# A change to a kernel

A Trainium2 kernel in raw Bass. Each change is traced through the code before it is run; then its result is given, and at the end why.

## The inputs

From the reference program:

~~~python
kernel_name = 'mk_decoder_preln_d1_seqx_r8_1fac6d'
~~~

The reference program's inputs, by name, type and shape:

~~~text
x: float32 [4, 512, 128]
ctx_1024: float32 [4, 77, 128]
L0_attn_Wq: float32 [128, 128]
L0_attn_Wk: float32 [128, 128]
L0_attn_Wv: float32 [128, 128]
L0_attn_Wo: float32 [128, 128]
L0_attn_bo: float32 [128]
L0_attn_w: float32 [16]
L0_attn_v: float32 [16]
L0_xattn_Wk: float32 [128, 128]
L0_xattn_Wv: float32 [128, 128]
L0_xattn_bv: float32 [128]
L0_xattn_Wq: float32 [128, 128]
L0_xattn_bq: float32 [128]
L0_xattn_Wo: float32 [128, 128]
L0_xattn_bo: float32 [128]
L0_ffn_ln_scale: float32 [128]
L0_ffn_ln_bias: float32 [128]
L0_ffn_attn_w: float32 [128, 128]
L0_ffn_attn_b: float32 [128]
L0_ffn_gate_w: float32 [8, 128]
L0_ffn_w1: float32 [8, 128, 512]
L0_ffn_b1: float32 [8, 512]
L0_ffn_w2: float32 [8, 512, 128]
L0_ffn_b2: float32 [8, 128]
L0_ffn_next_w: float32 [128, 128]
L0_ffn_next_b: float32 [128]
~~~

## The kernel

This version passes the check below. Parts that the changes do not touch are left out, as marked.

~~~python
from contextlib import ExitStack
import concourse.bass as bass
from concourse import mybir
ALU = mybir.AluOpType
ACT = mybir.ActivationFunctionType
AX = mybir.AxisListType
F32 = mybir.dt.float32
BF16 = mybir.dt.bfloat16
P = 128
LN_EPS = 1e-5
Q_PART = (0, 0, 1, 0, 2, 1)
K_PART = (0, 1, 0, 2, 0, 1)
SLOTS = len(Q_PART)
ROW_B1, ROW_B2, ROW_XBQ, ROW_LN_SCALE, ROW_LN_BIAS, ROW_ATTN_B, VEC_ROWS = 0, 32, 40, 41, 42, 43, 44
def decoder_kernel(nc, x, ctx_1024, L0_attn_Wq, L0_attn_Wk, L0_attn_Wv, L0_attn_Wo, L0_attn_bo, L0_attn_w,
                   L0_attn_v, L0_xattn_Wk, L0_xattn_Wv, L0_xattn_bv, L0_xattn_Wq, L0_xattn_bq, L0_xattn_Wo,
                   L0_xattn_bo, L0_ffn_ln_scale, L0_ffn_ln_bias, L0_ffn_attn_w, L0_ffn_attn_b, L0_ffn_w1,
                   L0_ffn_b1, L0_ffn_w2, L0_ffn_b2, L0_ffn_next_w, L0_ffn_next_b, out):
    B, N, D = x.shape
    H = L0_attn_w.shape[0]
    HD = D // H
    CL = ctx_1024.shape[1]
    E, _, FF = L0_ffn_w1.shape
    QT = N // P
    T = B * QT
    FC = FF // P
    HG = 4
    G = H // HG
    UNITS = G * QT
    STEPS = UNITS * HG
    VW = HD + 1
    MB = T // E
    STRIP = N + P
    PAIRS = E // QT
    BATCH_OF = [m * PAIRS + p for p in range(PAIRS) for m in range(MB)]
    ZS = 8
    SCORE_SCALE = 1.0 / float(HD) ** 0.5
    X_SCALE = 1.0 / float(D) ** 0.5
    FRONT = ("stats", "norm", "turn", "q", "k", "v", "parts")
    SIDE = ("vectors", "weights", "weights2", "context", "xkeys", "xvalues")
    STAGES = ("context", "context_turn", "attn_out", "xnorm", "xnorm_turn", "xquery", "xscore", "xprob_turn", "xcontext",
              "xout", "flat", "fnorm", "fnorm_turn", "xattn")
    SPARE = 7
    assert D == P and T % E == 0 and HG * 32 == P and PAIRS * MB == B and MB == 2
    with ExitStack() as ctx:
        def sb(name, shape, dt=F32):
            return ctx.enter_context(nc.sbuf_tensor(name, shape, dt))
        def sem(name):
            return ctx.enter_context(nc.semaphore(name))
        strip_dram = nc.dram_tensor("strip_scratch", [H, STRIP], F32, kind="Internal").ap()
        stack_dram = nc.dram_tensor("stack_scratch", [B, 2, H, SLOTS, HD, N], BF16, kind="Internal").ap()
        bank = ctx.enter_context(nc.psum_tensor("bank", [P, 8, 512], F32))
        ident = sb("ident", [P, P])
        res = sb("res", [P, T, D])
        norm = sb("norm", [P, T, D])
        flat = sb("flat", [P, T, D])
        featA = sb("featA", [P, B, N])
        featB = sb("featB", [P, B, N])
        xat = sb("xat", [P, B, N])
        stats = sb("stats", [P, QT, 6])
        mv = sb("mv", [P, T, 2])
        rstd = sb("rstd", [P, T])
        mhalf = sb("mhalf", [P, QT])
        parts = sb("parts", [P, B, 2, 3, N], BF16)
        q_stack = sb("q_stack", [P, H // 2, N], BF16)
        k_stack = sb("k_stack", [P, H // 2, N], BF16)
        gate = sb("gate", [P, H, N])
        zbuf = sb("zbuf", [P, ZS, N])
        probT = sb("probT", [P, 2 * HG, N])
        v_all = sb("v_all", [P, B, QT, H, VW])
        v_cur = sb("v_cur", [P, QT, H, VW])
        rowmax = sb("rowmax", [P, ZS])
        o_sb = sb("o_sb", [P, 2, P])
        ctx_sum = sb("ctx_sum", [P, T, H, VW])
        ctx_rec = sb("ctx_rec", [P, T, H])
        wq = sb("wq", [P, D])
        wk = sb("wk", [P, D])
        wv = sb("wv", [P, D])
        wo = sb("wo", [P, D])
        wT = sb("wT", [P, 6, D])
        XWK, XWV, XWQ, XWO, FAW, FNW = range(6)
# ... lines 82 to 84 left out
        bv_b = sb("bv_b", [P, D])
# ... lines 86 to 98 left out
        dist = xat[0:H, 0, :]
        strip = xat[0:H, 1:3, :].rearrange("h a n -> h (a n)")[:, 0:STRIP]
        xprob = featB
        xprobT = featA[0:CL, :, :]
        w2 = parts[:, :, :, :, :].rearrange("p b k r n -> p (b k r n)").bitcast(F32)[:, 0:E * FC * D].rearrange(
            "p (e c d) -> p e c d", e=E, c=FC)
        hid = gate[:, 0:4, :].rearrange("p a (c n) -> p (a c) n", c=2)
        eo = gate[:, 4:5, :].rearrange("p a (c n) -> p (a c) n", c=2)
        pre = gate[:, 5:6, :].rearrange("p a (c n) -> p (a c) n", c=2)
        act_out = gate[:, 6:7, :].rearrange("p a (c n) -> p (a c) n", c=2)
        y_out = gate[:, 7:8, :].rearrange("p a (c n) -> p (a c) n", c=2)
        ld_x = [sem(f"ld_x{b}") for b in range(B)]
        ld_hw, ld_proj, ld_vec, ld_raw, ld_bc, ld_ctx, ld_wo, ld_ffn = (
            sem(n) for n in ("ld_hw", "ld_proj", "ld_vec", "ld_raw", "ld_bc", "ld_ctx", "ld_wo", "ld_ffn"))
        pool_step, dve_step, act_step = sem("pool_step"), sem("dve_step"), sem("act_step")
        ident_ready, dist_ready, e_ready, strip_ready = (
            sem(n) for n in ("ident_ready", "dist_ready", "e_ready", "strip_ready"))
        negw_ready = sem("negw_ready")
        strip_written, gate_loaded = sem("strip_written"), sem("gate_loaded")
        ln_stats, ln_rstd, ln_done = ([sem(f"{n}{k}") for k in range(4)] for n in ("ln_stats", "ln_rstd", "ln_done"))
        xnT_psum, xnT_ready = sem("xnT_psum"), sem("xnT_ready")
        qk_psum, qk_hi, qk_res, qk_mid, qk_lo = (
            sem(n) for n in ("qk_psum", "qk_hi", "qk_res", "qk_mid", "qk_lo"))
        v_psum, v_ready = sem("v_psum"), sem("v_ready")
        side_psum, side_ready = sem("side_psum"), sem("side_ready")
        biased = sem("biased")
        stack_written = sem("stack_written")
        stack_loaded = [sem(f"stack_loaded{g}") for g in range(G)]
        v_copied, o_zero = sem("v_copied"), sem("o_zero")
        AHEAD = 5
        score_ready, rectified, gated, shifted_even, shifted_odd, turned, exped, masked, pv_done, o_copied, o_turned, ctx_saved = (
            sem(n) for n in ("score_ready", "rectified", "gated", "shifted_even", "shifted_odd", "turned", "exped", "masked", "pv_done",
                             "o_copied", "o_turned", "ctx_saved"))
        d_psum = {name: sem(f"psum_{name}") for name in STAGES}
        d_out = {name: sem(f"out_{name}") for name in STAGES}
        dve_passed, pool_passed = sem("dve_passed"), sem("pool_passed")
        xmax_ready = sem("xmax_ready")
        up_psum, hid_ready, down_psum, eo_ready, next_psum, pre_ready, act_ready, y_ready = (
            sem(n) for n in ("up_psum", "hid_ready", "down_psum", "eo_ready", "next_psum", "pre_ready",
                             "act_ready", "y_ready"))
        y_stored = [sem("y_stored0"), sem("y_stored1")]
        x_v = x.rearrange("b (q p) d -> b p q d", p=P)
        out_v = out.rearrange("b (q p) d -> q p b d", p=P)
        res_v = res[:, :, :].rearrange("p (b q) d -> p b q d", q=QT)
        def steps():
            for s in range(STEPS):
                u = s // HG
                yield s, u, u // QT, u % QT, (u // QT) * HG + s % HG
        def wait_batch(eng, signal, b, per_batch, k):
            if isinstance(b, int) and b * per_batch + k <= 0:
                return
            eng.wait_ge(signal, b * per_batch + k)
        def hold(eng, passed):
            eng.sem_inc(passed, 1)
        ACT_DELAY, DVE_DELAY, POOL_DELAY = -1, 1, 2
        def front_bank(name, b):
            return SPARE if b else {"turn": 3, "q": 4, "k": 5, "v": SPARE}[name]
        def stage_banks(b):
            return (bank[:, SPARE, :], bank[:, SPARE, :]) if b < B - 1 else (bank[:, 0, :], bank[:, 1, :])
        def spread(items, first, every):
            return [(first + int(i * every), item) for i, item in enumerate(items)]
        BESIDE = {
            0: spread([(name, b) for b in range(1, B) for name in FRONT] + [(name, None) for name in SIDE]
                      + [("bias", b) for b in range(B)], 1, 1.9),
            B - 1: spread([(name, b) for name in STAGES for b in range(B - 1)], 6, 1.35),
        }
        def beside(b, s, delay):
            if isinstance(b, int):
                for at, item in BESIDE.get(b, []):
                    if min(max(at + delay, 0), STEPS - 1) == s:
                        yield item
        def after_attention():
            tick = 0
            for i, name in enumerate(STAGES):
                yield "stage", name
                if i % 3 == 2 and tick < QT:
                    yield "tick", tick
                    tick += 1
            while tick < E + 3:
                yield "tick", tick
                tick += 1
        block = ctx.enter_context(nc.Block())
        @block.sync
        def _(sp):
            sp.dma_start(res[:, 0:QT, :], x_v[BATCH_OF[0]]).then_inc(ld_x[0], 16)
            sp.dma_start(hw[:, 0:1], L0_attn_w.rearrange("(h o) -> h o", o=1)).then_inc(ld_hw, 16)
            sp.dma_start(hw[:, 1:2], L0_attn_v.rearrange("(h o) -> h o", o=1)).then_inc(ld_hw, 16)
            for dst, src in ((wq, L0_attn_Wq), (wk, L0_attn_Wk), (wv, L0_attn_Wv)):
                sp.dma_start(dst[:, :], src).then_inc(ld_proj, 16)
            for b in range(1, B):
                sp.dma_start(res[:, b * QT:(b + 1) * QT, :], x_v[BATCH_OF[b]]).then_inc(ld_x[b], 16)
            sp.dma_start(vecs[ROW_B1:ROW_B1 + E * FC, :],
                         L0_ffn_b1.rearrange("e (c p) -> (e c) p", p=P)).then_inc(ld_vec, 16)
            sp.dma_start(vecs[ROW_B2:ROW_B2 + E, :], L0_ffn_b2).then_inc(ld_vec, 16)
            for row, src in ((ROW_XBQ, L0_xattn_bq), (ROW_LN_SCALE, L0_ffn_ln_scale),
                             (ROW_LN_BIAS, L0_ffn_ln_bias), (ROW_ATTN_B, L0_ffn_attn_b)):
                sp.dma_start(vecs[row:row + 1, :], src.rearrange("(o d) -> o d", o=1)).then_inc(ld_vec, 16)
            for i, src in enumerate((L0_xattn_Wk, L0_xattn_Wv, L0_xattn_Wq, L0_xattn_Wo, L0_ffn_attn_w,
                                     L0_ffn_next_w)):
                sp.dma_start(raw_w[:, i, :], src).then_inc(ld_raw, 16)
            for b in range(B):
                sp.dma_start(ctx_in[:, b, :], ctx_1024[BATCH_OF[b]]).then_inc(ld_ctx, 16)
            for dst, src in ((bo_b, L0_attn_bo), (bv_b, L0_xattn_bv), (xbo_b, L0_xattn_bo),
                             (nb_b, L0_ffn_next_b)):
                sp.dma_start(dst[:, :], bass.AP(tensor=src.tensor, offset=0, ap=[[0, P], [1, D]])
                             ).then_inc(ld_bc, 16)
            sp.dma_start(wo[:, :], L0_attn_Wo).then_inc(ld_wo, 16)
            sp.wait_ge(strip_ready, 1)
            sp.dma_start(strip_dram, strip).then_inc(strip_written, 16)
            sp.wait_ge(strip_written, 16)
            for g in range(G):
                sp.dma_start(gate[:, g * HG:(g + 1) * HG, :],
                             bass.AP(tensor=strip_dram.tensor, offset=g * HG * STRIP,
                                     ap=[[1, P], [STRIP, HG], [1, N]])).then_inc(gate_loaded, 16)
            def stack_batch(b, first):
                sp.wait_ge(qk_lo, b * 2 + 2)
                for qk, plan in ((0, Q_PART), (1, K_PART)):
                    for slot, part in enumerate(plan):
                        sp.dma_start(stack_dram[b, qk, :, slot, :, :], parts[:, b, qk, part, :]
                                     ).then_inc(stack_written, 16)
                sp.wait_ge(stack_written, b * (32 * SLOTS) + 32 * SLOTS)
                for g in range(G):
                    if not first:
                        sp.wait_ge(score_ready, b * STEPS - STEPS + (g + 1) * QT * HG)
                    for qk, dst in ((0, q_stack), (1, k_stack)):
                        for i in range(2):
                            h0 = g * HG + i
                            sp.dma_start(dst[64 * i:64 * i + SLOTS * HD, 2 * g:2 * g + 2, :],
                                         stack_dram[b, qk, h0:h0 + 3:2, :, :, :].rearrange("h s d t -> (s d) h t")
                                         ).then_inc(stack_loaded[g], 16)
            stack_batch(0, True)
            with sp.Fori(1, B) as b:
                stack_batch(b, False)
            sp.dma_start(w1[:, :, :], L0_ffn_w1.rearrange("e d f -> d e f")).then_inc(ld_ffn, 16)
            sp.dma_start(w2[:, :, :, :], L0_ffn_w2.rearrange("e (c p) d -> p e c d", p=P)).then_inc(ld_ffn, 16)
            for e in range(E):
                sp.wait_ge(y_ready, e + 1)
                sp.dma_start(out_v[e % QT, :, e // QT:B:PAIRS, :], y_out[:, e % 2, :].rearrange("p (m d) -> p m d", d=D)
                             ).then_inc(y_stored[e % 2], 16)
            for i in range(2):
                sp.wait_ge(y_stored[i], 16 * (E // 2))
        @block.gpsimd
        def _(pool):
            pool.memset(ident[:, :], 0.0).then_inc(pool_step, 1)
            pool.memset(mhalf[:, :], -0.5)
            pool.iota(dist, pattern=[[1, N]], base=0, channel_multiplier=0,
                      allow_small_or_imprecise_dtypes=True).then_inc(dist_ready, 1)
            pool.wait_ge(pool_step, 1)
            pool.affine_select(out=ident[:, :], in_=ident[:, :], compare_op=ALU.not_equal, fill=1.0, base=0,
                               pattern=[[-1, P]], channel_multiplier=1).then_inc(ident_ready, 1)
            steps_done = [1]
            def layer_norm_rstd(k, b):
                ts = slice(b * QT, (b + 1) * QT)
                pool.wait_ge(ln_stats[k], b + 1)
                pool.tensor_scalar(rstd[:, ts], mv[:, ts, 1], LN_EPS, 1.0, ALU.add, ALU.mult
                                   ).then_inc(pool_step, 1)
                steps_done[0] += 1
                pool.wait_ge(pool_step, steps_done[0])
                pool.tensor_tensor(rstd[:, ts], rstd[:, ts], mhalf[:, :], ALU.pow).then_inc(ln_rstd[k], 1)
            def low_part(i):
                b, qk = i // 2, i % 2
                pool.wait_ge(qk_mid, i + 1)
                pool.tensor_tensor(parts[:, b, qk, 2, :], residue[:, i % 2, :], parts[:, b, qk, 1, :],
                                   ALU.subtract).then_inc(qk_lo, 1)
            def front(name, b):
                if name == "stats":
                    layer_norm_rstd(0, b)
                elif name == "v":
                    low_part(2 * b)
                elif name == "parts":
                    low_part(2 * b + 1)
                elif name == "bias":
                    if b == 0:
                        pool.wait_ge(ld_bc, 64)
                    pool.wait_ge(ln_done[0], b + 1)
                    for t in range(b * QT, (b + 1) * QT):
                        pool.tensor_tensor(res[:, t, :], res[:, t, :], bo_b[:, :], ALU.add).then_inc(biased, 1)
            def stage(name, b):
                if name == "attn_out":
                    layer_norm_rstd(1, b)
                elif name == "xnorm_turn":
                    pool.wait_ge(ln_done[1], b + 1)
                    for t in range(b * QT, (b + 1) * QT):
                        pool.tensor_tensor(res[:, t, :], res[:, t, :], xbo_b[:, :], ALU.add).then_inc(biased, 1)
                elif name == "xout":
                    layer_norm_rstd(2, b)
                elif name == "flat":
                    layer_norm_rstd(3, b)
            for name in FRONT:
                front(name, 0)
            def mask(b, u):
                if isinstance(b, int) and b * UNITS + u < 0:
                    return
                qt = u % QT
                wait_batch(pool, exped, b, STEPS, HG * (u + 1))
                hold(pool, pool_passed)
                diag = probT[:, (u % 2) * HG:(u % 2) * HG + HG, qt * P:(qt + 1) * P]
                pool.affine_select(out=diag, in_=diag, compare_op=ALU.is_ge, fill=0.0, base=0,
                                   pattern=[[0, HG], [1, P]], channel_multiplier=-1).then_inc(masked, 1)
            def batch(b):
                for s, u, g, qt, h in steps():
                    n = (qt + 1) * P
                    if s % (QT * HG) == 0:
                        pool.wait_ge(v_ready, b + 1)
                        wait_batch(pool, pv_done, b, UNITS, (g + 1) * QT - UNITS)
                        hs = slice(g * HG, (g + 1) * HG)
                        pool.tensor_copy(v_cur[:, :, hs, :].rearrange("p k h w -> p k (h w)"),
                                         v_all[:, b, :, hs, :].rearrange("p k h w -> p k (h w)")
                                         ).then_inc(v_copied, 1)
                    if s % 2 == 1:
                        pool.wait_ge(gated, b * STEPS + s + 1)
                        hold(pool, pool_passed)
                        pool.tensor_scalar(zbuf[:, s % ZS, 0:n], zbuf[:, s % ZS, 0:n], -1.0,
                                           rowmax[:, s % ZS:s % ZS + 1], ALU.mult, ALU.add
                                           ).then_inc(shifted_odd, 1)
                    if s % HG == 1:
                        mask(b, u - 1)
                    for name, slot in beside(b, s, POOL_DELAY):
                        (front if b == 0 else stage)(name, slot)
            batch(0)
            with pool.Fori(1, B - 1) as b:
                batch(b)
            batch(B - 1)
# ... lines 322 to 326 left out
        def _(act):
            def o_copy(b, u):
                if isinstance(b, int) and b * UNITS + u < 0:
                    return
                wait_batch(act, pv_done, b, UNITS, u + 1)
                wait_batch(act, o_turned, b, UNITS, u - 1)
                nc.scalar.copy(o_sb[:, u % 2, :], bank[:, 6, 0:P]).then_inc(o_copied, 1)
            def ctx_save(b, u):
                if isinstance(b, int) and b * UNITS + u < 0:
                    return
                tile = b * QT + u % QT if u >= 0 else b * QT - QT + u % QT
                g = u % UNITS // QT
                wait_batch(act, o_turned, b, UNITS, u + 1)
                nc.scalar.copy(ctx_sum[:, tile, g * HG:(g + 1) * HG, :],
                               bank[:, 6, P:2 * P].rearrange("p (h w) -> p h w", w=32)[:, :, 0:VW]
                               ).then_inc(ctx_saved, 1)
# ... lines 343 to 348 left out
            def high(i):
                act.wait_ge(qk_psum, i + 1)
                nc.scalar.copy(parts[:, i // 2, i % 2, 0, :], bank[:, front_bank(("q", "k")[i % 2], i // 2), :]
                               ).then_inc(qk_hi, 1)
            def mid(i):
                act.wait_ge(qk_res, i + 1)
                nc.scalar.copy(parts[:, i // 2, i % 2, 1, :], residue[:, i % 2, :]).then_inc(qk_mid, 1)
            def front(name, b):
                if name == "turn":
                    act.wait_ge(xnT_psum, b + 1)
                    nc.scalar.copy(featA[:, b, :], bank[:, front_bank("turn", b), :]).then_inc(xnT_ready, 1)
                elif name == "q":
                    high(2 * b)
                elif name == "k":
                    high(2 * b + 1)
                    mid(2 * b)
                elif name == "v":
                    mid(2 * b + 1)
                elif name in SIDE[:5]:
                    n = SIDE.index(name)
                    dst, cols = ((vecT[:, :], VEC_ROWS), (wT[:, 0:4, :].rearrange("p a d -> p (a d)"), 4 * D),
                                 (wT[:, 4:6, :].rearrange("p a d -> p (a d)"), 2 * D),
                                 (ctxT[:, :, :].rearrange("p b s -> p (b s)"), B * CL),
                                 (kpT[:, :, :].rearrange("p b s -> p (b s)"), B * CL))[n]
                    act.wait_ge(side_psum, n + 1)
                    nc.scalar.copy(dst, bank[:, SPARE, 0:cols]).then_inc(side_ready, 1)
            def stage(name, b):
                low, high = stage_banks(b)
# ... lines 377 to 402 left out
            def rectify(b, s):
                n = (s // HG % QT + 1) * P
                act.wait_ge(score_ready, b * STEPS + s + 1)
                nc.scalar.activation(bank[:, s % 4, 0:n], bank[:, s % 4, 0:n], ACT.Relu).then_inc(rectified, 1)
            def batch(b, last_batch):
                for s, u, g, qt, h in steps():
                    n = (qt + 1) * P
                    if s % 2 == 0:
                        if s + AHEAD < STEPS:
                            rectify(b, s + AHEAD)
                        elif not last_batch:
                            rectify(b + 1, s + AHEAD - STEPS)
                    act.wait_ge(turned, b * STEPS + s + 1)
                    if s % HG == 0:
                        wait_batch(act, pv_done, b, UNITS, u - 1)
                    nc.scalar.activation(probT[:, (u % 2) * HG + s % HG, 0:n], bank[:, 4 + s % 2, 0:n],
                                         ACT.Exp, scale=-1.0 if s % 2 else 1.0).then_inc(exped, 1)
                    if s % HG == 2:
                        o_copy(b, u - 1)
                    if s % HG == 0:
                        ctx_save(b, u - 2)
                    for name, slot in beside(b, s, ACT_DELAY):
                        (front if b == 0 else stage)(name, slot)
            for s in range(1, AHEAD, 2):
                rectify(0, s)
            batch(0, False)
            with act.Fori(1, B - 1) as b:
                batch(b, False)
            batch(B - 1, True)
            ctx_save(B, -2)
            o_copy(B, -1)
# ... lines 434 to 455 left out
        def _(dve):
            chain = [0]
            def link(ins):
                chain[0] += 1
                ins.then_inc(dve_step, 1)
                dve.wait_ge(dve_step, chain[0])
            def layer_norm_stats(k, b):
                for q in range(QT):
                    last = dve.bn_stats(stats[:, q, :], res[:, b * QT + q, :] if k < 3 else flat[:, b * QT + q, :])
                link(last)
                for q in range(QT):
                    last = dve.bn_aggr(mv[:, b * QT + q, :], stats[:, q, :])
                last.then_inc(ln_stats[k], 1)
                dve.wait_ge(ln_stats[k], b + 1)
            def layer_norm_apply(k, b):
                src, dst = (res, norm) if k < 2 else (res, flat) if k == 2 else (flat, norm)
                dve.wait_ge(ln_rstd[k], b + 1)
                for q in range(QT):
                    t = b * QT + q
                    last = dve.tensor_scalar(dst[:, t, :], src[:, t, :], mv[:, t, 0:1], rstd[:, t:t + 1],
                                             ALU.subtract, ALU.mult)
                last.then_inc(ln_done[k], 1)
            dve.memset(strip[:, 0:P - 1], 0.0)
            dve.memset(strip[:, STRIP - 1:STRIP], 0.0)
            dve.memset(v_all[:, :, :, :, HD:VW].rearrange("p b k h w -> p (b k h w)"), 1.0)
            dve.memset(bank[:, 6, 0:P], 0.0).then_inc(o_zero, 1)
            dve.wait_ge(ld_hw, 32)
# ... lines 483 to 489 left out
            link(dve.reciprocal(dist, dist))
            dve.tensor_scalar(strip[:, P - 1:P - 1 + N], dist, hw[:, 4:5], None, ALU.mult).then_inc(strip_ready, 1)
            def front(name, b):
                if name == "stats":
                    dve.wait_ge(ld_x[b], 16)
                    layer_norm_stats(0, b)
                elif name == "norm":
                    layer_norm_apply(0, b)
                elif name in ("q", "k"):
                    i = 2 * b + (name == "k")
                    dve.wait_ge(qk_hi, i + 1)
                    if i >= 2:
                        dve.wait_ge(qk_lo, i - 1)
                    dve.tensor_tensor(residue[:, i % 2, :], bank[:, front_bank(name, b), :],
                                      parts[:, b, i % 2, 0, :], ALU.subtract).then_inc(qk_res, 1)
                elif name == "v":
                    dve.wait_ge(v_psum, b + 1)
                    dve.tensor_copy(v_all[:, b, :, :, 0:HD].rearrange("p k h w -> p (k h) w"),
                                    bank[:, front_bank(name, b), :].rearrange("p (k h w) -> p (k h) w", h=H, w=HD)
                                    ).then_inc(v_ready, 1)
                elif name == "xvalues":
                    dve.wait_ge(side_psum, 6)
                    dve.tensor_tensor(vp[:, :, :], bank[0:CL, SPARE, :].rearrange("p (b d) -> p b d", d=D),
                                      bv_b[0:CL, :].rearrange("p (o d) -> p o d", o=1).to_broadcast([CL, B, D]),
                                      ALU.add).then_inc(side_ready, 1)
            def stage(name, b):
                ts = slice(b * QT, (b + 1) * QT)
                low, high = stage_banks(b)
                if name == "context":
                    dve.wait_ge(ctx_saved, (b + 1) * UNITS)
                    link(dve.reciprocal(ctx_rec[:, ts, :], ctx_sum[:, ts, :, HD]))
                    dve.tensor_tensor(norm[:, ts, :].rearrange("p t (h w) -> p (t h) w", w=HD),
                                      ctx_sum[:, ts, :, 0:HD].rearrange("p t h w -> p (t h) w"),
                                      ctx_rec[:, ts, :].rearrange("p t (h o) -> p (t h) o", o=1
                                                                  ).to_broadcast([P, QT * H, HD]),
                                      ALU.mult).then_inc(d_out[name], 1)
                elif name == "attn_out":
                    dve.wait_ge(d_psum[name], b + 1)
# ... lines 528 to 547 left out
                    for q in range(QT):
                        t = b * QT + q
                        last = dve.scalar_tensor_tensor(out=res[:, t, :], in0=high[:, q * P:(q + 1) * P],
                                                        scalar=xrec[:, t:t + 1], in1=res[:, t, :],
                                                        op0=ALU.mult, op1=ALU.add)
                    link(last)
                    layer_norm_stats(2, b)
                elif name == "flat":
                    layer_norm_apply(2, b)
                    dve.wait_ge(ln_done[2], b + 1)
                    layer_norm_stats(3, b)
                elif name == "fnorm":
                    layer_norm_apply(3, b)
            for name in FRONT[2:]:
                front(name, 0)
            dve.wait_ge(gate_loaded, 16 * G)
            def shift(b, s):
                n = (s // HG % QT + 1) * P
                wait_batch(dve, gated, b, STEPS, s + 1)
                dve.tensor_scalar(zbuf[:, s % ZS, 0:n], zbuf[:, s % ZS, 0:n], 0.0, rowmax[:, s % ZS:s % ZS + 1],
                                  ALU.max, ALU.subtract).then_inc(shifted_even, 1)
            def batch(b):
                for s, u, g, qt, h in steps():
                    n = (qt + 1) * P
                    wait_batch(dve, turned, b, STEPS, s - ZS + 1)
                    if s % 2 == 1:
                        dve.wait_ge(rectified, b * (STEPS // 2) + s // 2 + 1)
                    else:
                        dve.wait_ge(score_ready, b * STEPS + s + 1)
                    hold(dve, dve_passed)
                    dve.tensor_tensor_reduce(zbuf[:, s % ZS, 0:n], bank[:, s % 4, 0:n],
                                             gate[:, h, 0:n][:, ::-1], 1.0, 0.0, ALU.mult, ALU.max,
                                             rowmax[:, s % ZS:s % ZS + 1]).then_inc(gated, 1)
                    if s % 2 == 1:
                        shift(b, s - 1)
                    for name, slot in beside(b, s, DVE_DELAY):
                        (front if b == 0 else stage)(name, slot)
            batch(0)
            with dve.Fori(1, B - 1) as b:
                batch(b)
            batch(B - 1)
            def tick(i):
                if 2 <= i < E + 2:
# ... lines 591 to 594 left out
                    dve.tensor_tensor(pre[:, f % 2, :].rearrange("p (m d) -> p m d", d=D),
                                      bank[:, 7, 0:MB * D].rearrange("p (m d) -> p m d", d=D),
                                      nb_b[:, :].rearrange("p (o d) -> p o d", o=1).to_broadcast([P, MB, D]),
                                      ALU.add).then_inc(pre_ready, 1)
                if i >= 3:
# ... lines 600 to 614 left out
            for what, which in after_attention():
                if what == "stage":
                    stage(which, B - 1)
                else:
                    tick(which)
        @block.tensor
        def _(pe):
            mm, turn = nc.tensor.matmul, nc.tensor.transpose
            pe.wait_ge(ident_ready, 1)
            pe.wait_ge(ld_proj, 48)
            def front(name, b):
                if name == "turn":
                    pe.wait_ge(ln_done[0], b + 1)
                    if b:
                        pe.wait_ge(v_ready, b)
                    for q in range(QT):
                        last = turn(bank[:, front_bank(name, b), q * P:(q + 1) * P], norm[:, b * QT + q, :],
                                    ident[:, :])
                    last.then_inc(xnT_psum, 1)
                elif name in ("q", "k"):
                    pe.wait_ge(xnT_ready, b + 1)
                    if b and name == "k":
                        pe.wait_ge(qk_res, 2 * b + 1)
                    mm(bank[:, front_bank(name, b), :], (wq if name == "q" else wk)[:, :], featA[:, b, :],
                       start=True, stop=True).then_inc(qk_psum, 1)
                elif name == "v":
                    if b:
                        pe.wait_ge(qk_res, 2 * b + 2)
                    for q in range(QT):
                        last = mm(bank[:, front_bank(name, b), q * P:(q + 1) * P],
                                  featA[:, b, q * P:(q + 1) * P], wv[:, :], start=True, stop=True)
                    last.then_inc(v_psum, 1)
                elif name in SIDE:
                    n = SIDE.index(name)
                    if n:
                        pe.wait_ge(side_ready, n)
                    if name == "vectors":
                        pe.wait_ge(v_ready, B)
                        pe.wait_ge(ld_vec, 96)
                        last = turn(bank[:, SPARE, 0:VEC_ROWS], vecs[:, :], ident[0:VEC_ROWS, 0:VEC_ROWS])
                    elif name == "weights":
                        pe.wait_ge(ld_raw, 96)
                        for i in range(4):
                            last = turn(bank[:, SPARE, i * P:(i + 1) * P], raw_w[:, i, :], ident[:, :])
                    elif name == "weights2":
                        for i in range(2):
                            last = turn(bank[:, SPARE, i * P:(i + 1) * P], raw_w[:, 4 + i, :], ident[:, :])
                    elif name == "context":
                        pe.wait_ge(ld_ctx, 16 * B)
                        for i in range(B):
                            last = turn(bank[:, SPARE, i * CL:(i + 1) * CL], ctx_in[:, i, :], ident[0:CL, 0:CL])
                    elif name == "xkeys":
                        last = mm(bank[:, SPARE, 0:B * CL], wT[:, XWK, :],
                                  ctxT[:, :, :].rearrange("p b s -> p (b s)"), start=True, stop=True)
                    elif name == "xvalues":
                        for i in range(B):
                            last = mm(bank[0:CL, SPARE, i * P:(i + 1) * P], ctxT[:, i, :], wT[:, XWV, :],
                                      start=True, stop=True)
                    last.then_inc(side_psum, 1)
            read_out = dict(d_out, attn_out=ln_stats[1], xout=ln_stats[2])
            bank_user = [None]
            def stage(name, b):
# ... lines 677 to 689 left out
                elif name == "attn_out":
# ... lines 691 to 693 left out
                    for cols, t in tiles:
                        last = mm(high[:, cols], featA[:, b, cols], wo[:, :], start=True, stop=True)
                elif name == "xquery":
                    pe.wait_ge(d_out["xnorm_turn"], b + 1)
                    last = mm(high, wT[:, XWQ, :], featA[:, b, :], start=True, stop=True)
                elif name == "xscore":
                    pe.wait_ge(d_out["xquery"], b + 1)
                    for cols, t in tiles:
                        last = mm(low[:, cols.start:cols.start + CL], featB[:, b, cols], kpT[:, b, :],
                                  start=True, stop=True)
                elif name == "xprob_turn":
                    pe.wait_ge(d_out["xscore"], b + 1)
                    for cols, t in tiles:
                        last = turn(high[0:CL, cols], xprob[:, b, cols.start:cols.start + CL], ident[:, :])
                elif name == "xcontext":
                    pe.wait_ge(d_out["xprob_turn"], b + 1)
                    last = mm(low, vp[:, b, :], xprobT[:, b, :], start=True, stop=True)
                elif name == "xout":
                    pe.wait_ge(d_out["xcontext"], b + 1)
                    for cols, t in tiles:
                        last = mm(high[:, cols], featA[:, b, cols], wT[:, XWO, :], start=True, stop=True)
                elif name == "xattn":
                    pe.wait_ge(d_out["fnorm_turn"], b + 1)
                    mm(high, wT[:, FAW, :], featB[:, b, :], start=True, stop=False, skip_group_check=True)
                    for cols, t in tiles:
                        last = mm(high[:, cols], flat[:, t, :], ident[:, :], start=False,
                                  stop=(t % QT == QT - 1), skip_group_check=True)
                last.then_inc(d_psum[name], 1)
            for name in FRONT:
                front(name, 0)
            pe.wait_ge(o_zero, 1)
            plan = list(steps())
            LAG = 2
            def scores(b, s):
                _, u, g, qt, h = plan[s]
                n, i, j = (qt + 1) * P, h % 2, h // 2
                if s % (QT * HG) == 0:
                    pe.wait_ge(stack_loaded[g], b * 64 + 64)
                wait_batch(pe, gated, b, STEPS, s - 3)
                r = slice(64 * i, 64 * i + SLOTS * HD)
                mm(bank[:, s % 4, 0:n], q_stack[r, j, qt * P:(qt + 1) * P], k_stack[r, j, 0:n],
                   start=True, stop=True).then_inc(score_ready, 1)
            def turn_step(b, s):
                if isinstance(b, int) and b * STEPS + s < 0:
                    return
                qt = s // HG % QT
                wait_batch(pe, shifted_odd if s % 2 else shifted_even, b, STEPS // 2, s // 2 + 1)
                wait_batch(pe, exped, b, STEPS, s - 1)
                for k in range(qt + 1):
                    last = turn(bank[:, 4 + s % 2, k * P:(k + 1) * P], zbuf[:, s % ZS, k * P:(k + 1) * P],
                                ident[:, :])
                last.then_inc(turned, 1)
            def values(b, u):
                if isinstance(b, int) and b * UNITS + u < 0:
                    return
                g, qt = u % UNITS // QT, u % QT
                wait_batch(pe, masked, b, UNITS, u + 1)
                wait_batch(pe, ctx_saved, b, UNITS, u)
                if qt == 0:
                    wait_batch(pe, v_copied, b, G, g + 1)
                for k in range(qt + 1):
                    for i in range(HG):
                        last = mm(bank[32 * i:32 * i + VW, 6, 0:P], v_cur[:, k, g * HG + i, :],
                                  probT[:, (u % 2) * HG + i, k * P:(k + 1) * P],
                                  start=(k == 0), stop=(k == qt))
                last.then_inc(pv_done, 1)
            def turn_context(b, u):
                if isinstance(b, int) and b * UNITS + u < 0:
                    return
                wait_batch(pe, o_copied, b, UNITS, u + 1)
                turn(bank[:, 6, P:2 * P], o_sb[:, u % 2, :], ident[:, :]).then_inc(o_turned, 1)
            def batch(b, last_batch):
                for s in range(STEPS):
                    if s + 3 < STEPS:
                        scores(b, s + 3)
                    elif not last_batch:
                        scores(b + 1, s + 3 - STEPS)
                    turn_step(b, s - LAG)
                    if s % HG == 0:
                        values(b, s // HG - 2)
                    if s % HG == 2:
                        turn_context(b, s // HG - 2)
                    for name, slot in beside(b, s, 0):
                        (front if b == 0 else stage)(name, slot)
            for s in range(3):
                scores(0, s)
            batch(0, False)
            with pe.Fori(1, B - 1) as b:
                batch(b, False)
            batch(B - 1, True)
            for s in range(-LAG, 0):
                turn_step(B, s)
# ... lines 786 to 789 left out
            def tick(i):
                if i < E:
# ... lines 792 to 795 left out
                    for c in range(FC):
                        if i >= 1 and c % 2 == 0:
                            pe.wait_ge(hid_ready, (i - 1) * FC + c + 2)
                        mm(bank[:, 4 + c // 2, (c % 2) * MB * P:(c % 2 + 1) * MB * P], w1[:, i, c * P:(c + 1) * P],
                           xat[:, p * MB:(p + 1) * MB, q * P:(q + 1) * P], start=True, stop=True
                           ).then_inc(up_psum, 1)
                if 2 <= i < E + 2:
# ... lines 803 to 806 left out
                    for m in range(MB):
                        last = mm(bank[:, 7, m * P:(m + 1) * P], eo[:, f % 2, m * P:(m + 1) * P],
                                  wT[:, FNW, :], start=True, stop=True)
                    last.then_inc(next_psum, 1)
                if 1 <= i < E + 1:
# ... lines 812 to 814 left out
                    for c in range(FC):
                        pe.wait_ge(hid_ready, f * FC + c + 1)
                        last = mm(bank[:, 6, 0:MB * P], w2[:, f, c, :], hid[:, (f % 2) * FC + c, :],
                                  start=(c == 0), stop=(c == FC - 1))
                    last.then_inc(down_psum, 1)
# ... lines 820 to 824 left out
_INS = ['x', 'ctx_1024', 'L0_attn_Wq', 'L0_attn_Wk', 'L0_attn_Wv', 'L0_attn_Wo', 'L0_attn_bo', 'L0_attn_w',
# ... lines 826 to 828 left out
def kernel(**inputs):
    import numpy as _np
    import concourse.bacc as _bacc
    from concourse import mybir as _mybir
    from concourse.bass_utils import run_bass_kernel_spmd as _run
    nc = _bacc.Bacc("TRN2", target_bir_lowering=False, num_devices=1)
    arrays, args = {}, []
    for name in _INS:
        a = _np.ascontiguousarray(inputs[name])
        arrays[f"in_{name}"] = a
        args.append(nc.dram_tensor(f"in_{name}", a.shape, _mybir.dt.from_np(a.dtype), kind="ExternalInput").ap())
    shape = tuple(inputs["x"].shape)
    args.append(nc.dram_tensor("out_x", shape, _mybir.dt.float32, kind="ExternalOutput").ap())
# ... lines 842 to 845 left out
~~~

## The check

Each version is built for the chip and then run in the instruction-level simulator with its race detector on. The run must end, and the outputs must be finite and agree with the reference within bounds. A version can fail by a data race, a semaphore race, a deadlock, NaN or inf, wrong values, a read of memory that it has not written, or a refusal by the build. The simulator fills memory that was never written with NaN and refuses most reads of bytes that still belong to an earlier tile.

## Change 1, to the kernel above

~~~diff
--- before.py
+++ after.py
@@ -8,8 +8,8 @@
 BF16 = mybir.dt.bfloat16
 P = 128
 LN_EPS = 1e-5
-Q_PART = (0, 0, 1, 0, 2, 1)
-K_PART = (0, 1, 0, 2, 0, 1)
+Q_PART = (0, 0, 0, 1, 1, 2)
+K_PART = (0, 1, 2, 0, 1, 0)
 SLOTS = len(Q_PART)
 ROW_B1, ROW_B2, ROW_XBQ, ROW_LN_SCALE, ROW_LN_BIAS, ROW_ATTN_B, VEC_ROWS = 0, 32, 40, 41, 42, 43, 44
 def decoder_kernel(nc, x, ctx_1024, L0_attn_Wq, L0_attn_Wk, L0_attn_Wv, L0_attn_Wo, L0_attn_bo, L0_attn_w,
@@ -48,7 +48,7 @@
         def sem(name):
             return ctx.enter_context(nc.semaphore(name))
         strip_dram = nc.dram_tensor("strip_scratch", [H, STRIP], F32, kind="Internal").ap()
-        stack_dram = nc.dram_tensor("stack_scratch", [B, 2, H, SLOTS, HD, N], BF16, kind="Internal").ap()
+        stack_dram = nc.dram_tensor("stack_scratch", [B, 2, H, HD, SLOTS, N], BF16, kind="Internal").ap()
         bank = ctx.enter_context(nc.psum_tensor("bank", [P, 8, 512], F32))
         ident = sb("ident", [P, P])
         res = sb("res", [P, T, D])
@@ -62,8 +62,7 @@
         rstd = sb("rstd", [P, T])
         mhalf = sb("mhalf", [P, QT])
         parts = sb("parts", [P, B, 2, 3, N], BF16)
-        q_stack = sb("q_stack", [P, H // 2, N], BF16)
-        k_stack = sb("k_stack", [P, H // 2, N], BF16)
+        qk_stack = sb("qk_stack", [P, 2, H // 2, N], BF16)
         gate = sb("gate", [P, H, N])
         zbuf = sb("zbuf", [P, ZS, N])
         probT = sb("probT", [P, 2 * HG, N])
@@ -114,7 +113,8 @@
         ident_ready, dist_ready, e_ready, strip_ready = (
             sem(n) for n in ("ident_ready", "dist_ready", "e_ready", "strip_ready"))
         negw_ready = sem("negw_ready")
-        strip_written, gate_loaded = sem("strip_written"), sem("gate_loaded")
+        strip_written = sem("strip_written")
+        gate_loaded = [sem(f"gate_loaded{g}") for g in range(G)]
         ln_stats, ln_rstd, ln_done = ([sem(f"{n}{k}") for k in range(4)] for n in ("ln_stats", "ln_rstd", "ln_done"))
         xnT_psum, xnT_ready = sem("xnT_psum"), sem("xnT_ready")
         qk_psum, qk_hi, qk_res, qk_mid, qk_lo = (
@@ -187,6 +187,36 @@
                 sp.dma_start(dst[:, :], src).then_inc(ld_proj, 16)
             for b in range(1, B):
                 sp.dma_start(res[:, b * QT:(b + 1) * QT, :], x_v[BATCH_OF[b]]).then_inc(ld_x[b], 16)
+            def write_stack(b):
+                sp.wait_ge(qk_lo, b * 2 + 2)
+                for slot, run in ((0, 3), (3, 2), (5, 1)):
+                    q_part, k_part = Q_PART[slot], K_PART[slot]
+                    sp.dma_start(stack_dram[b, 0, :, :, slot:slot + run, :].rearrange("h d s t -> (h d) s t"),
+                                 parts[:, b, 0, q_part:q_part + 1, :].to_broadcast([P, run, N])
+                                 ).then_inc(stack_written, 16)
+                    sp.dma_start(stack_dram[b, 1, :, :, slot:slot + run, :].rearrange("h d s t -> (h d) s t"),
+                                 parts[:, b, 1, k_part:k_part + run, :]).then_inc(stack_written, 16)
+                sp.wait_ge(stack_written, b * 96 + 96)
+            def read_stack(b, g):
+                for i in range(2):
+                    h0 = g * HG + i
+                    for qk in range(2):
+                        sp.dma_start(qk_stack[64 * i:64 * i + SLOTS * HD, qk, 2 * g:2 * g + 2, :],
+                                     stack_dram[b, qk, h0:h0 + 3:2, :, :, :].rearrange("h d s t -> (d s) h t")
+                                     ).then_inc(stack_loaded[g], 16)
+            sp.wait_ge(strip_ready, 1)
+            sp.dma_start(strip_dram, strip).then_inc(strip_written, 16)
+            sp.wait_ge(strip_written, 16)
+            def read_gate(g):
+                sp.dma_start(gate[:, g * HG:(g + 1) * HG, :],
+                             bass.AP(tensor=strip_dram.tensor, offset=g * HG * STRIP,
+                                     ap=[[1, P], [STRIP, HG], [1, N]])).then_inc(gate_loaded[g], 16)
+            read_gate(0)
+            write_stack(0)
+            for g in range(G):
+                if g:
+                    read_gate(g)
+                read_stack(0, g)
             sp.dma_start(vecs[ROW_B1:ROW_B1 + E * FC, :],
                          L0_ffn_b1.rearrange("e (c p) -> (e c) p", p=P)).then_inc(ld_vec, 16)
             sp.dma_start(vecs[ROW_B2:ROW_B2 + E, :], L0_ffn_b2).then_inc(ld_vec, 16)
@@ -203,32 +233,11 @@
                 sp.dma_start(dst[:, :], bass.AP(tensor=src.tensor, offset=0, ap=[[0, P], [1, D]])
                              ).then_inc(ld_bc, 16)
             sp.dma_start(wo[:, :], L0_attn_Wo).then_inc(ld_wo, 16)
-            sp.wait_ge(strip_ready, 1)
-            sp.dma_start(strip_dram, strip).then_inc(strip_written, 16)
-            sp.wait_ge(strip_written, 16)
-            for g in range(G):
-                sp.dma_start(gate[:, g * HG:(g + 1) * HG, :],
-                             bass.AP(tensor=strip_dram.tensor, offset=g * HG * STRIP,
-                                     ap=[[1, P], [STRIP, HG], [1, N]])).then_inc(gate_loaded, 16)
-            def stack_batch(b, first):
-                sp.wait_ge(qk_lo, b * 2 + 2)
-                for qk, plan in ((0, Q_PART), (1, K_PART)):
-                    for slot, part in enumerate(plan):
-                        sp.dma_start(stack_dram[b, qk, :, slot, :, :], parts[:, b, qk, part, :]
-                                     ).then_inc(stack_written, 16)
-                sp.wait_ge(stack_written, b * (32 * SLOTS) + 32 * SLOTS)
+            with sp.Fori(1, B) as b:
+                write_stack(b)
                 for g in range(G):
-                    if not first:
-                        sp.wait_ge(score_ready, b * STEPS - STEPS + (g + 1) * QT * HG)
-                    for qk, dst in ((0, q_stack), (1, k_stack)):
-                        for i in range(2):
-                            h0 = g * HG + i
-                            sp.dma_start(dst[64 * i:64 * i + SLOTS * HD, 2 * g:2 * g + 2, :],
-                                         stack_dram[b, qk, h0:h0 + 3:2, :, :, :].rearrange("h s d t -> (s d) h t")
-                                         ).then_inc(stack_loaded[g], 16)
-            stack_batch(0, True)
-            with sp.Fori(1, B) as b:
-                stack_batch(b, False)
+                    sp.wait_ge(score_ready, b * STEPS - STEPS + (g + 1) * QT * HG)
+                    read_stack(b, g)
             sp.dma_start(w1[:, :, :], L0_ffn_w1.rearrange("e d f -> d e f")).then_inc(ld_ffn, 16)
             sp.dma_start(w2[:, :, :, :], L0_ffn_w2.rearrange("e (c p) d -> p e c d", p=P)).then_inc(ld_ffn, 16)
             for e in range(E):
@@ -560,7 +569,6 @@
                     layer_norm_apply(3, b)
             for name in FRONT[2:]:
                 front(name, 0)
-            dve.wait_ge(gate_loaded, 16 * G)
             def shift(b, s):
                 n = (s // HG % QT + 1) * P
                 wait_batch(dve, gated, b, STEPS, s + 1)
@@ -569,6 +577,8 @@
             def batch(b):
                 for s, u, g, qt, h in steps():
                     n = (qt + 1) * P
+                    if isinstance(b, int) and b == 0 and s % (QT * HG) == 0:
+                        dve.wait_ge(gate_loaded[g], 16)
                     wait_batch(dve, turned, b, STEPS, s - ZS + 1)
                     if s % 2 == 1:
                         dve.wait_ge(rectified, b * (STEPS // 2) + s // 2 + 1)
@@ -731,7 +741,7 @@
                     pe.wait_ge(stack_loaded[g], b * 64 + 64)
                 wait_batch(pe, gated, b, STEPS, s - 3)
                 r = slice(64 * i, 64 * i + SLOTS * HD)
-                mm(bank[:, s % 4, 0:n], q_stack[r, j, qt * P:(qt + 1) * P], k_stack[r, j, 0:n],
+                mm(bank[:, s % 4, 0:n], qk_stack[r, 0, j, qt * P:(qt + 1) * P], qk_stack[r, 1, j, 0:n],
                    start=True, stop=True).then_inc(score_ready, 1)
             def turn_step(b, s):
                 if isinstance(b, int) and b * STEPS + s < 0:
~~~

### Trace

1. The diff, hunk by hunk.
   - `Q_PART`/`K_PART`: same length, new order.
   - `stack_dram`: the last axes go from `SLOTS, HD, N` to `HD, SLOTS, N`.
   - `q_stack` and `k_stack` become one `qk_stack [P, 2, H // 2, N]`.
   - `gate_loaded` becomes a list of G semaphores.
   - Sync: strip, gate and batch-0 stack work moves ahead of the `vecs`, `raw_w`, `ctx_in`, bias and `wo` loads. `write_stack` uses 6 DMAs in place of 12, and `read_stack` has a new row order.
   - Sync: the old block is removed, and the `Fori` calls the new helpers.
   - DVE: `dve.wait_ge(gate_loaded, 16 * G)` is removed. A wait per group enters `batch` for b = 0.
   - PE: `scores` reads `qk_stack`.

2. Sizes. `ROW_B2` starts at 32 and `ROW_XBQ` at 40, so E = 8 and FC = 4. `MB == 2` gives T = 16. The rows `64 * i + SLOTS * HD` must stay within 128, so HD ≤ 10. `32 * i + VW` and the 512-column bank views fit H = 16, HD = 8, N = 512, QT = 4 and B = 4. Then G = 4, UNITS = 16, STEPS = 64, and one group is 16 steps.

3. Do the slot pairs still cover the same products? The old pairs (q,k) are (0,0), (0,1), (1,0), (0,2), (2,0), (1,1). The new ones are (0,0), (0,1), (0,2), (1,0), (1,1), (2,0). The set is the same, and only the summation order differs.

4. Does `write_stack` put the right part in each slot? The runs are (0,3), (3,2), (5,1).
   - Run 0: q_part 0 is broadcast over slots 0–2. K takes parts 0:3, which matches `K_PART` 0,1,2.
   - Run 3: q_part 1 goes to slots 3–4. K takes 0:2, which matches 0,1.
   - Run 5: q_part 2 goes to slot 5. K takes 0:1, which matches 0.

   Every slot 0–5 is written once for q and once for k, so no slot of `stack_dram[b]` is left unwritten.

5. Shapes of these DMAs. `stack_dram[b, 0, :, :, slot:slot + run, :]` is [16, 8, run, 512]. The h step is 8·6·512 = 24576 and the d step 3072. Since 8·3072 = 24576, `(h d)` folds to 128 rows. The source `parts[:, b, 0, q_part:q_part + 1, :]` is [128, 1, 512], broadcast to [128, run, 512]. The partition comes from dim 0. The Trainium skill's DMA page lets a source repeat and asks that a destination name each element once; the destination does. Both sides are BF16, so the SP queue needs no cast, and the innermost run is 1024 bytes. The destination step of 0 that would be dangerous does not occur.

6. Does the count of `stack_written` agree? 3 runs × 2 DMAs × 16 = 96 per batch, and the wait is `b * 96 + 96`. For b = 0 it is 96, for b = 1 192, for b = 3 384. Each wait needs every increment issued so far, and the next batch's DMAs are issued after it, so no partial completion can satisfy it early. The reads of `stack_dram[b]` follow the full count, as the skill's DMA page requires for a dependent DMA.

7. `read_stack`. For g = 0, i = 1: h0 = 1, slice 1:4:2 gives heads 1 and 3. For g = 3, i = 1: h0 = 13, slice 13:16:2 gives 13 and 15, in bounds. `"h d s t -> (d s) h t"` has steps 3072 and 512, and 6·512 = 3072, so it folds to 48 rows at step 512. The destination is partitions 0–47 or 64–111, columns `2 * g:2 * g + 2`, [48, 2, 512]. Row d·6 + s is the same for q and k, so the contraction pairs each d and slot correctly.

8. PE operands. For h = 5, g = 1: i = 1, j = 2. `qk_stack[64:112, 0, 2, ...]` and `qk_stack[64:112, 1, 2, 0:n]` were filled by g = 1, i = 1, heads 5 and 7, in columns 2 and 3. Head 5 is column 2, as needed. The matmul start partition is still 0 or 64. The combined buffer occupies the same bytes per partition as the two it replaces (2·8·512·2 = 16384).

9. Could PE read a group before it is loaded, or a reload overwrite it early? Each `read_stack` increments `stack_loaded[g]` 4 × 16 = 64, and `pe.wait_ge(stack_loaded[g], b * 64 + 64)` runs at s = 0, 16, 32, 48. For b ≥ 1 the loop keeps `sp.wait_ge(score_ready, b * STEPS - STEPS + (g + 1) * QT * HG)`: b = 1, g = 0 gives 16, and b = 3, g = 3 gives 192. That is the completion of the last matmul of that group in the previous batch. Different groups use different columns. This closes both directions.

10. Gate. The removed DVE wait covered all four loads. Readers of `gate[:, h, ...]` are the `tensor_tensor_reduce` calls, with h in group g. In `batch(0)`, at s = 0, 16, 32, 48, `dve.wait_ge(gate_loaded[g], 16)` precedes them, one DMA per semaphore. `batch(1..2)` under `Fori` has a register b, so no wait is emitted; the same queue has already passed all four in batch 0. `batch(3)` likewise. The FFN reuse of `gate` comes after all attention, hence after all four waits.

11. Does the earlier position of the waits deadlock Sync? `strip_ready` comes from DVE after `ld_hw` and the distance work; `hw` is loaded before. Lines of that DVE work are left out; the printed inputs are `hw` and `dist`. `qk_lo` ≥ 2 needs front 0: `ld_x[0]`, `ld_proj`, `ident_ready`, all issued before. DVE signals `strip_ready` before its q/k/v front, and it no longer meets a gate wait until `batch(0)`. The `ld_bc`, `ld_vec`, `ld_raw`, `ld_ctx` waits of the printed code sit in `batch(0)` beside-items, after front 0.

12. Suppose batch 0 stalls on late side loads: does Sync depend on it before issuing them? Between `write_stack(0)` and the `vecs` load there are only DMA issues, with `read_gate` and `read_stack` carrying no wait. So the loads are issued, and then `write_stack(1)` waits for `qk_lo` ≥ 4, which needs `ld_x[1]`, issued early. The circle does not form.

13. Aliases. `strip` and `dist` lie in `xat`; the strip DMA is finished at `strip_written` ≥ 16, before any gate load, and DVE passes a gate wait before later stages write `xat`. `w2` overlays `parts`, and its DMA is issued after the last `write_stack` wait of 384, so all reads of `parts` are complete. Three more semaphores stay within the 256 on the core, of which some are reserved.

14. Weighing. No printed line leaves a read unordered or a count short. The riskiest access is the transposed stack read-back through `stack_dram`, closed by `sp.wait_ge(stack_written, b * 96 + 96)` and the identical d·6 + s order of q and k. Next is the gate read, closed by `dve.wait_ge(gate_loaded[g], 16)`. Stage and prologue lines left out remain a small uncertainty. The forecast is a pass.

Verdict before the run: it passes the check (chance of passing: 90 in 100).

### Result

The version failed with a data race.

~~~text
RaceCondition: Single-core race (core 0)
READ(bv_b) without proper synchronization with prior op WRITE(bv_b) that updates ld_bc to 32, but this READ only waited on ld_bc >= 0. The prior op is SDMA packets on HWDGE queue of SP (qSPDynamicHW) engines 0,1,2,3,4,5,6,7,8,9,10,11,12,13,14,15 (#53 on engine 0).
Prior Instruction I-109 :  SP DMACopy out=[dt.float32@bv_b_set:[[128, 128], [1, 128]]] in=[dt.float32@in_L0_xattn_bv_set:[[0, 128], [1, 128]]] queue=qSPDynamicHW mode=Copy oob_is_err=True cce_op=AluOpType.bypass single_packet=False ant_dge_precooked=True  update:S[ld_bc]+=16
Current Instruction I-2726 : DVE TensorTensor wait:S[side_psum]>=6 out=[dt.float32@vp_set:[[512, 77], [1, 512]]] in=[dt.float32@bank_set+3584:[[4096, 77], [1, 512]], dt.float32@bv_b_set:[[128, 77], [0, 4], [1, 128]]] op=AluOpType.add  update:S[side_ready]++1
~~~

## Trying a fix

The message pairs SP's load of `bv_b`, the second `ld_bc` DMA (count 32), with DVE's `xvalues` add, which waits for `side_psum` 6 and for nothing on `ld_bc`. In the passing version the gate loads followed the bias loads on SP's queue. A semaphore increment lands after earlier writes of its engine, so `dve.wait_ge(gate_loaded, 16 * G)` also covered `bv_b`. Change 1 calls `read_gate` for every group before issuing the `ld_bc` loads, so no gate wait covers them. The cure is DVE's own wait for the whole count, 64 for four loads: 32 could be made up partly of later loads' increments. Placed in `xvalues`, it also precedes DVE's later read of `nb_b` in `tick`. Pool already waits for 64 before `bo_b` and `xbo_b`; the printed PE reads of `vecs`, `raw_w` and `ctx_in` have full waits.

~~~diff
--- before.py
+++ after.py
@@ -518,4 +518,5 @@
                                     ).then_inc(v_ready, 1)
                 elif name == "xvalues":
+                    dve.wait_ge(ld_bc, 64)
                     dve.wait_ge(side_psum, 6)
                     dve.tensor_tensor(vp[:, :, :], bank[0:CL, SPARE, :].rearrange("p (b d) -> p b d", d=D),
~~~

The wait for 64 needs all four bias loads complete, so both `bv_b` and the later `nb_b` read are ordered. No deadlock follows: Sync issues these loads after `write_stack(0)` and the batch-0 reads, which need only front 0, already passed by DVE. No count changes. The remaining risk is another read that leaned on the old queue order in left-out lines, such as `wo`; batch 1's `stack_loaded` increments still follow that load, so this likely holds. Chance of passing: 88 in 100.

The patched version passed the check.

The run confirms that a full `ld_bc` wait on DVE removes the reported race, with no deadlock or second fault; the patched version was not run on a chip. The patch cures the fault and keeps all of change 1. It holds `xvalues` until all four bias loads are in; a separate semaphore for `bv_b` would ask for one. That `wo` stays covered rests partly on left-out lines, as the try said.

## Why change 1 failed

The rule, from the message and the Trainium skill's DMA page, is that a read of DMA-written bytes needs a wait that implies the full increment. Before the change DVE had one only indirectly: by that page an increment lands after its engine's earlier writes, and the `bv_b` and gate loads both span 128 partitions, hence the same 16 engines. On a chip nothing orders the pair in the failing version, so stale `bv_b` is possible; not run.

The trace in hindsight. Step 10 went wrong. It treated the removed wait as a guard of `gate` alone: "Readers of `gate[:, h, ...]` are the `tensor_tensor_reduce` calls". It never asked which earlier loads on SP that wait had also covered, though step 1 recorded the move ahead of the "bias" loads.

Step 12 checked the moved loads only for a circular wait. Step 11 listed "The `ld_bc`, `ld_vec`, `ld_raw`, `ld_ctx` waits" without matching each moved destination to its reader. Step 14's "No printed line leaves a read unordered" is therefore false.

The printed code showed it: in the failing version the only printed `ld_bc` wait is Pool's, and `bv_b` is read on DVE. With B = 4, `xvalues` is item 26 counted from 0, at 1 + int(49.4) = 50, and DVE step 51. PE first waits for a batch-1 stack load in `scores(1, 0)` at step 61, too late to help. The arithmetic of steps 3 to 7 on slots, shapes and stack counts holds.

To carry over. When a change moves DMA loads behind others on one queue, or splits a wait on a later load, list every moved destination and find a wait on its reader's engine that still implies its full increment; the old wait may have covered it only through issue order.
